# A change to a kernel

A Trainium2 kernel in Tile for eight cores. Each change is traced through the code before it is run; then its result is given, and at the end why.

## The inputs

From the reference program:

~~~python
kernel_name = 'mk_adaln_d1_jaxref_r4_1663d6'
~~~

The reference program's inputs, by name, type and shape, before any split over the cores:

~~~text
L0_attn_hidden_states: bfloat16 [2, 2048, 512]
L0_attn_in_proj_w: bfloat16 [2048, 512]
L0_attn_conv_w: bfloat16 [1024, 1, 4]
L0_attn_conv_b: bfloat16 [1024]
L0_attn_x_proj_w: bfloat16 [160, 1024]
L0_attn_dt_proj_w: bfloat16 [1024, 128]
L0_attn_dt_proj_b: bfloat16 [1024]
L0_attn_A_log: bfloat16 [1024, 16]
L0_attn_D: bfloat16 [1024]
L0_attn_out_proj_w: bfloat16 [512, 1024]
L0_ffn_factors: bfloat16 [8, 512, 512]
L0_ffn_bias: bfloat16 [512]
L0_c: bfloat16 [2, 512]
L0_wmod: bfloat16 [512, 3072]
~~~

## The kernel

This version passes the check below. Parts that the changes do not touch are left out, as marked.

~~~python
from contextlib import ExitStack
import numpy as np
import concourse.bass as bass
from concourse import mybir
BF = mybir.dt.bfloat16
F32 = mybir.dt.float32
AF = mybir.ActivationFunctionType
ALU = mybir.AluOpType
GROUPS = [list(range(8))]
W8 = ("core_a", "core_b", "hbm")
P = 128
NST = 16
EPS = 1e-5
NCH = 4
TC = 512
# ... lines 16 to 29 left out
def kernel(tc, ins, outs):
# ... lines 31 to 39 left out
    with ExitStack() as es:
        const = es.enter_context(tc.sbuf_pool(name="const", bufs=1))
        work = es.enter_context(tc.sbuf_pool(name="work", bufs=2))
        small = es.enter_context(tc.sbuf_pool(name="small", bufs=4))
        bcp = es.enter_context(tc.sbuf_pool(name="bcp", bufs=2))
        scp = es.enter_context(tc.sbuf_pool(name="scp", bufs=3))
        psm = es.enter_context(tc.psum_pool(name="psm", bufs=3))
        psb = es.enter_context(tc.psum_pool(name="psb", bufs=2))
        psy = es.enter_context(tc.psum_pool(name="psy", bufs=1))
# ... lines 49 to 51 left out
        def exchange(dst, src, **word):
            while open_colls:
                yield
            open_colls.append(1)
            ncoll[0] += 1
            with tc.collective(replica_groups=GROUPS, shared_outs=[dst], sems=1, stream=f"x{ncoll[0] % 4}") as cc:
                yield
                (recv,) = cc.sems
                inc = cc.remote_dma_broadcast_einops(dst, src, remote_sem=recv, **word)
                cc.wait_inc(recv, inc, acquire=[dst])
            open_colls.pop()
            yield
        def gather(dst, src, pat="R p f -> S p R f"):
            return exchange(dst, src, repeat=pat)
        def a2a(dst, src, pat="R p S f -> S p R f"):
            return exchange(dst, src, rearrange=pat)
        def run(g):
            for _ in g:
                pass
# ... lines 71 to 73 left out
        nc.scalar.activation(warm[:], zero1[:], AF.Silu)
        pid = nc.sync.partition_id()
        q = pid % 4
        identf = const.tile([P, P], F32, name="identf")
# ... lines 78 to 85 stand in the diff
            for par in range(2):
                nc.sync.dma_start(
# ... lines 88 to 93 stand in the diff
        x4 = x[0].rearrange("(c t) h -> c t h", c=NCH)
        t0 = (q * P + 509) % 512
        nc.sync.dma_start(out=xh[0:3, :], in_=x4[0, bass.ds(t0, 3), :])
# ... lines 97 to 111 stand in the diff
        nc.sync.dma_start(out=dtb[:], in_=ins["L0_attn_dt_proj_b"][:].rearrange("(p o) -> p o", o=1))
        alog = const.tile([P, NST], BF, name="alog")
# ... lines 114 to 121 stand in the diff
        nc.sync.dma_start(out=biasr[:], in_=ins["L0_ffn_bias"][:].rearrange("(o e) -> o e", o=1))
        epst = const.tile([P, 1], F32, name="epst")
        nc.gpsimd.memset(epst[:], EPS)
        nhalf = const.tile([P, 1], F32, name="nhalf")
        nc.gpsimd.memset(nhalf[:], -0.5)
        ident = const.tile([P, P], BF, name="ident")
        nc.vector.tensor_copy(ident[:], identf[:])
# ... lines 129 to 134 stand in the diff
            mvt = small.tile([P, 2], F32, name="mvt")
            nc.vector.bn_aggr(mvt[:rows], st[:rows])
            rs = small.tile([P, 1], F32, name="rs")
            if on_pool:
                ve = small.tile([P, 1], F32, name="ve")
                nc.gpsimd.tensor_tensor(out=ve[:rows], in0=mvt[:rows, 1:2], in1=epst[:rows], op=ALU.add)
                nc.gpsimd.tensor_tensor(out=rs[:rows], in0=ve[:rows], in1=nhalf[:rows], op=ALU.pow)
            else:
                lv = small.tile([P, 1], F32, name="ve")
                nc.scalar.activation(lv[:rows], mvt[:rows, 1:2], AF.Ln, bias=epst[:rows])
                nc.scalar.activation(rs[:rows], lv[:rows], AF.Exp, scale=-0.5)
            return mvt, rs
# ... lines 147 to 208 stand in the diff
                nc.vector.tensor_scalar(out=cdiag[:, i, :], in0=ident[:], scalar1=convwf[:, i:i + 1], scalar2=None, op0=ALU.mult)
            else:
# ... lines 211 to 216 stand in the diff
        m = const.tile([P, 24], F32, name="m")
# ... lines 218 to 243 stand in the diff
            return ap.rearrange("p t (j two) -> p t two j", two=2)
        def par_out(ap):
            return ap.rearrange("p t (two j) -> p t two j", two=2)
        def inproj(chs, e, ):
            nt = len(chs)
            pp = psm.tile([P, nt, w], F32, name="ph", tag="mm")
            for k in range(4):
                nc.tensor.matmul(pp[:], lhsT=WT[0][:, e, k * P:(k + 1) * P], rhs=hTs[chs][:, k, :, :], start=(k == 0), stop=(k == 3))
            return pp
        def evac_h(chs, e, pp, dve):
            hp = work.tile([P, len(chs), w], BF, name=f"hp{len(chs)}", bufs=3)
            if dve:
                nc.vector.tensor_copy(hp[:], pp[:])
            else:
                nc.scalar.activation(hp[:], pp[:], AF.Copy)
            return hp
        def conv(chs, e, hp, pool_, tag):
            pc = pool_.tile([P, len(chs), P], F32, name="pc", tag=tag)
            for t in range(4):
                nc.tensor.matmul(pc[:], lhsT=cdiag[:, e * 4 + t, :], rhs=hp[:, :, t:t + P], start=(t == 0), stop=(t == 3))
            return pc
        def evac_u(u, e, pc, silu):
            nc.scalar.activation(par_out(u[:, e]), deint(pc[:]), AF.Silu if silu else AF.Identity, bias=cbt[:, e:e + 1])
        def gate(chs, e):
            pp = psm.tile([P, len(chs), P], F32, name="pg", tag="mm")
            for k in range(4):
                nc.tensor.matmul(pp[:], lhsT=WT[1][:, e, k * P:(k + 1) * P], rhs=hTs[chs][:, k, :, 3:w], start=(k == 0), stop=(k == 3))
            return pp
# ... lines 272 to 278 stand in the diff
            return t[:].rearrange("p r t f -> p r (t f)")
        def xproj(chs, u):
            nt = len(chs)
            dl = work.tile([P, nt * P], BF, name="dl", bufs=1)
            bc = work.tile([32, nt * P], BF, name="bc", bufs=1)
            pd = psm.tile([P, nt, P], F32, name="pd", tag="mm")
            for e in range(8):
                nc.tensor.matmul(pd[:], lhsT=XPT[:, e, 0:P], rhs=u[:, e], start=(e == 0), stop=(e == 7))
            pb = psm.tile([32, nt, P], F32, name="pb", tag="mm")
            for e in range(8):
# ... lines 289 to 295 stand in the diff
            DLt = recv_tile(nt, f"DL{chs[0]}")
            yield from gather(fl(DLt), dl[:])
            BCd = nc.dram_tensor(f"BC{chs[0]}", [32, nt * 2, 8, 64], BF)
            yield from gather(BCd[:, :, :, :], bc[:].rearrange("p (t j) -> p t j", j=64), "R p t j -> S p t R j")
            for t, c in enumerate(chs):
                DL[c] = DLt[:, :, t, :]
                BC[c] = BCd[:, 2 * t:2 * t + 2, :, :].rearrange("n t r j -> n t (r j)")
        def send_u(chs, u):
            Ut = recv_tile(len(chs), f"U{chs[0]}")
            yield from a2a(fl(Ut), fl(u))
            for t, c in enumerate(chs):
                UA[c] = Ut[:, :, t, :]
        def send_g(chs, gt):
            Gt = recv_tile(len(chs), f"G{chs[0]}")
# ... lines 310 to 348 stand in the diff
        nc.tensor.transpose(tp[:], dtw[:], ident[:])
        dtwt = const.tile([P, P], BF, name="dtwt")
        nc.vector.tensor_copy(dtwt[:], tp[:])
        dtbf = const.tile([P, 1], F32, name="dtbf")
        nc.vector.tensor_copy(dtbf[:], dtb[:])
# ... lines 354 to 356 left out
        nc.vector.tensor_scalar(out=ddiag[:], in0=ident[:], scalar1=dvf[:], scalar2=None, op0=ALU.mult)
        nc.vector.tensor_scalar(out=aneg[:], in0=aneg[:], scalar1=-1.0, scalar2=None, op0=ALU.mult)
        def pview(ap):
            return ap.rearrange("p r (t j) -> p t r j", t=2)
        chunk = [dict() for _ in range(NCH)]
        def prep(c):
            d = chunk[c]
            U = pview(UA[c])
# ... lines 365 to 382 stand in the diff
            yield
            nc.vector.tensor_tensor(out=dt[:], in0=dt[:], in1=e1[:], op=ALU.add)
            dts = work.tile([P, TC], F32, name="dts")
            nc.vector.tensor_tensor(out=dts[:], in0=dt[:, 0, :], in1=dt[:, 1, :], op=ALU.add)
            dtu = work.tile([P, 2, TC], BF, name="dtu")
            nc.vector.tensor_tensor(out=dtu[:].rearrange("p t (r j) -> p t r j", j=64), in0=dt[:].rearrange("p t (r j) -> p t r j", j=64), in1=U, op=ALU.mult)
            d.update(dt=dt, dts=dts, dtu=dtu, U=U)
            yield
        def prep_q0(c):
            d = chunk[c]
            bs = small.tile([16, TC], BF, name="bs", bufs=1)
            nc.sync.dma_start(out=bs[:], in_=BC[c][0:16, 0, :])
            cs = small.tile([16, TC], BF, name="cs", bufs=1)
            nc.sync.dma_start(out=cs[:], in_=BC[c][16:32, 0, :])
            yield
            bcm = small.tile([16, TC], BF, name="bcm", bufs=1)
            nc.vector.tensor_tensor(out=bcm[:], in0=bs[:], in1=cs[:], op=ALU.mult)
            pq = psm.tile([P, TC], F32, name="pq", tag="mm")
            nc.tensor.matmul(pq[:], lhsT=onesb[:], rhs=bcm[:], start=True, stop=True)
            yield
            q0 = work.tile([P, TC], BF, name="q0")
# ... lines 404 to 414 stand in the diff
                normalize(xr[c][:], P, xn[:, t, :], sts[t])
            yield
            hT = hTs[chs]
            prev = None
            for k in range(5):
                cur = None
                if k < 4:
                    cur = psm.tile([P, nt, P], BF, name="tph", tag="mm")
                    for t in range(nt):
# ... lines 424 to 432 stand in the diff
            pps, hps, pcs = {}, {}, {}
# ... lines 434 to 467 stand in the diff
                cur = gate(gchs, e) if e < 8 else None
                if e > 0:
                    evac_g(gt, e - 1, prev, False)
                prev = cur
                yield
        def gates(gchs):
            gt = send_tile(len(gchs), f"g{gchs[0]}")
            yield from gate_raw(gchs, gt)
            f = gt[:].rearrange("p e t f -> p (e t f)")
            nc.scalar.activation(f, f, AF.Silu)
            yield
            yield from send_g(gchs, gt)
        wts = {}
        def out_prep():
            tp = psm.tile([P, 512], BF, name="tpo", tag="mm")
# ... lines 483 to 503 stand in the diff
                    nc.scalar.activation(dg[:], identf[:], AF.Copy, scale=gv[:, k:k + 1])
                    nc.tensor.matmul(rp[:, k * P:(k + 1) * P], lhsT=ones[:], rhs=dg[:], start=True, stop=True)
                yield
# ... lines 507 to 526 stand in the diff
            yield
            nc.sync.dma_start(out=WF, in_=WFd[:, :, :].rearrange("(k t) p e -> (t p) k e", t=2))
            yield
            br = const.tile([1, 512], BF, name="br")
            nc.vector.tensor_tensor(out=br[:], in0=biasr[:], in1=row[0:1, :], op=ALU.mult)
            for k in range(4):
# ... lines 533 to 543 stand in the diff
                nc.tensor.matmul(po[:], lhsT=YR[:, e, :], rhs=wts["WO"][:, e, :], start=False, stop=(e == 7))
            yield
            mvt, rs = ln_stats(po[:], P, True)
            yield
# ... lines 548 to 557 stand in the diff
            yield
            for k in range(4):
                nc.scalar.activation(h2[:, k, :], tp[:, k, :], AF.Identity, scale=cb1[:, k:k + 1], bias=sb[:, k:k + 1])
            yield
            nc.tensor.matmul(po[:], lhsT=onesb[0:1, :], rhs=wts["br"][:], start=False, stop=False, skip_group_check=True)
# ... lines 563 to 569 stand in the diff
            yield
            for b in range(2):
                for par in range(2):
                    nc.sync.dma_start(
# ... lines 574 to 580 stand in the diff
            if 2 * k < NG:
                c, n = divmod(2 * k, NST)
                Bts[k] = bcp.tile([P, 2, 2, TC], BF, name="Bt", tag="Bt")
                nc.sync.dma_start(out=Bts[k][:], in_=BC[c][n:n + 2].partition_broadcast(P))
        def load_c(k):
            if 2 * k < NG:
                c, n = divmod(2 * k, NST)
                Cts[k] = bcp.tile([P, 2, 2, TC], BF, name="Ct", tag="Ct")
                nc.sync.dma_start(out=Cts[k][:], in_=BC[c][16 + n:18 + n].partition_broadcast(P))
        def exps(g):
# ... lines 591 to 593 left out
            d = chunk[c]
            a01 = scp.tile([P, 2, TC], BF, name="a01", bufs=4)
            nc.scalar.activation(a01[:], d["dt"][:], AF.Exp, scale=aneg[:, n:n + 1])
            a2 = scp.tile([P, TC], F32, name="a2")
            nc.scalar.activation(a2[:], d["dts"][:], AF.Exp, scale=aneg[:, n:n + 1])
            As[g] = (a01, a2)
        def input_b(g):
# ... lines 601 to 603 left out
            b = scp.tile([P, 2, TC], BF, name="b")
            nc.vector.tensor_tensor(out=b[:], in0=chunk[c]["dtu"][:], in1=Bts[g // 2][:, g % 2], op=ALU.mult)
            Bs[g] = b
        def input_p(g):
# ... lines 608 to 612 left out
            pb2 = psb.tile([P, TC], F32, name="pb2")
# ... lines 614 to 616 left out
        def scan(g):
# ... lines 618 to 620 left out
            pb2 = Bs.pop(g)
# ... lines 622 to 625 left out
        def outputs(g):
            c, n = divmod(g, NST)
            s = S[n // 4]
            a01 = As.pop(g)[0]
            z = scp.tile([P, 2, TC], BF, name="z", bufs=4)
            Ct = Cts[g // 2]
            nc.gpsimd.tensor_tensor(out=z[:, 1, :].rearrange("p (b h) -> p b h", b=2), in0=s[:, n % 4, :, 1:H + 1],
                                    in1=Ct[:, g % 2, 1, :].rearrange("p (b h) -> p b h", b=2), op=ALU.mult)
            w_ = scp.tile([P, 2, H], BF, name="w")
            nc.vector.tensor_tensor(out=w_[:], in0=a01[:, 0, :].rearrange("p (b h) -> p b h", b=2), in1=s[:, n % 4, :, 0:H], op=ALU.mult)
            nc.gpsimd.tensor_tensor(out=z[:, 0, :], in0=w_[:].rearrange("p b h -> p (b h)"), in1=Ct[:, g % 2, 0, :], op=ALU.mult)
            if n % 4 == 3 and c < NCH - 1:
                nc.gpsimd.tensor_copy(s[:, :, :, 0:1], s[:, :, :, H:H + 1])
            Zs[g] = z
        def accumulate(g):
# ... lines 641 to 643 left out
            d = chunk[c]
            if n == 0:
                yps[c] = psy.tile([P, 2, TC], F32, name="yp")
                for par in range(2):
                    nc.tensor.matmul(yps[c][:, par, :], lhsT=ddiag[:], rhs=d["U"][:, par], start=True, stop=False)
                nc.tensor.matmul(yps[c][:, 0, :], lhsT=ident[:], rhs=d["q0"][:], start=False, stop=False)
            z = Zs.pop(g)
# ... lines 651 to 675 stand in the diff
        load_b(1)
        load_c(1)
        exps(0)
# ... lines 679 to 681 left out
        for g in range(NG):
            for start, rate, make in TASKS:
                if start == g:
                    tasks.append((rate, make()))
# ... lines 686 to 697 left out
            for t in list(tasks):
                for _ in range(t[0]):
                    if next(t[1], "end") == "end":
                        tasks.remove(t)
                        break
        for t in tasks:
            run(t[1])
# ... lines 705 to 708 stand in the diff
~~~

## The check

Each version is built for the chip and then run in the instruction-level simulator with its race detector on. The run must end, and the outputs must be finite and agree with the reference within bounds. A version can fail by a data race, a semaphore race, a deadlock, NaN or inf, wrong values, a read of memory that it has not written, or a refusal by the build. The simulator fills memory that was never written with NaN and refuses most reads of bytes that still belong to an earlier tile. Tile gives a tile its slot at its first write; tiles of one tag take their slots in the order in which the code first writes them, while other ready work may be reordered; a deadlock over slots is found when the kernel is built.

## Change 1, to the kernel above

~~~diff
--- before.py
+++ after.py
@@ -78,8 +78,6 @@
         nc.scalar.dma_start(out=identf[:], in_=ident_dram[:, :])
         cmod = const.tile([8, P], BF, name="cmod")
         nc.scalar.dma_start(out=cmod[:], in_=ins["L0_c"][:, :].rearrange("b (k p) -> (b k) p", p=P))
-        wmod = bcp.tile([P, 4, 384], BF, name="wmod", tag="Ct")
-        nc.scalar.dma_start(out=wmod[:], in_=ins["L0_wmod"][:, :].rearrange("(k p) n -> p k n", p=P))
         win = bcp.tile([P, 2, 512], BF, name="win", tag="Bt")
         xr = [const.tile([P, 512], BF, name=f"xr{c}") for c in range(NCH)]
         def load_x(c):
@@ -88,6 +86,8 @@
                     out=xr[c][par * 64:par * 64 + 64, :],
                     in_=x[0, bass.ds(q * P + c * TC, P), :].rearrange("(j two) h -> two j h", two=2)[par])
         nc.sync.dma_start(out=win[:, 0, :], in_=ins["L0_attn_in_proj_w"][bass.ds(pid * P, P), :])
+        wmod = bcp.tile([P, 4, 384], BF, name="wmod", tag="Ct")
+        nc.sync.dma_start(out=wmod[:], in_=ins["L0_wmod"][:, :].rearrange("(k p) n -> p k n", p=P))
         load_x(0)
         xh = const.tile([P, 512], BF, name="xh")
         nc.vector.memset(xh[:], 0.0)
@@ -97,15 +97,16 @@
         nc.sync.dma_start(out=xh[3:12, :], in_=x4[bass.ds((q + 3) // 4, 3), bass.ds(t0, 3), :])
         tab = const.tile([P, 4], F32, name="tab")
         nc.sync.dma_start(out=tab[:], in_=table_dram[bass.ds(pid, 1), :].rearrange("a b -> (a b)").partition_broadcast(P))
-        nc.sync.dma_start(out=win[:, 1, :], in_=ins["L0_attn_in_proj_w"][bass.ds(pid * P + 1024, P), :])
         convw = const.tile([P, 8, 4], BF, name="convw")
         nc.sync.dma_start(out=convw[:], in_=ins["L0_attn_conv_w"][:, :, :].rearrange("(k p) o t -> p k (o t)", p=P))
-        convb = const.tile([8, P], BF, name="convb")
-        nc.sync.dma_start(out=convb[:], in_=ins["L0_attn_conv_b"][:].rearrange("(k p) -> k p", p=P))
         wxp0 = const.tile([P, P], BF, name="wxp0")
         nc.sync.dma_start(out=wxp0[:], in_=ins["L0_attn_x_proj_w"][0:P, :])
         wxp1 = const.tile([32, P], BF, name="wxp1")
         nc.sync.dma_start(out=wxp1[:], in_=ins["L0_attn_x_proj_w"][P:160, :])
+        convb = const.tile([8, P], BF, name="convb")
+        nc.sync.dma_start(out=convb[:], in_=ins["L0_attn_conv_b"][:].rearrange("(k p) -> k p", p=P))
+        load_x(1)
+        nc.sync.dma_start(out=win[:, 1, :], in_=ins["L0_attn_in_proj_w"][bass.ds(pid * P + 1024, P), :])
         dtw = const.tile([P, P], BF, name="dtw")
         nc.sync.dma_start(out=dtw[:], in_=ins["L0_attn_dt_proj_w"][:, :])
         dtb = const.tile([P, 1], BF, name="dtb")
@@ -114,8 +115,8 @@
         nc.sync.dma_start(out=alog[:], in_=ins["L0_attn_A_log"][:, :])
         dvec = const.tile([P, 1], BF, name="dvec")
         nc.sync.dma_start(out=dvec[:], in_=ins["L0_attn_D"][:].rearrange("(p o) -> p o", o=1))
-        for c in range(1, NCH):
-            load_x(c)
+        load_x(2)
+        load_x(3)
         wout = const.tile([P, 4, P], BF, name="wout")
         nc.sync.dma_start(out=wout[:], in_=ins["L0_attn_out_proj_w"][:, :].rearrange("(k p) e -> p k e", p=P))
         biasr = const.tile([1, 512], BF, name="biasr")
@@ -129,6 +130,10 @@
         ones = const.tile([P, P], F32, name="ones")
         onesb = const.tile([16, P], BF, name="onesb")
         S = [const.tile([P, 4, 2, H + 2], BF, name=f"S{g}") for g in range(4)]
+        for g in range(4):
+            nc.gpsimd.memset(S[g][:, :, :, 0:1], 0.0)
+        nc.gpsimd.memset(onesb[:], 1.0)
+        nc.gpsimd.memset(ones[:], 1.0)
         def ln_stats(src, rows, on_pool):
             st = small.tile([P, 6], F32, name="st")
             nc.vector.bn_stats(st[:rows], src)
@@ -147,62 +152,53 @@
         def normalize(src, rows, dst, st):
             nc.vector.tensor_scalar(out=dst, in0=src, scalar1=st[0][:rows, 0:1], scalar2=st[1][:rows],
                                     op0=ALU.subtract, op1=ALU.mult)
+        WT = [const.tile([P, 8, 512], BF, name=f"WT{a}") for a in range(2)]
+        wt_my = [const.tile([P, 512], BF, name=f"wt_my{a}") for a in range(2)]
+        gW = gather(WT[0][:], wt_my[0][:])
+        next(gW)
+        def transpose_w(a):
+            tp = psm.tile([P, 512], BF, name="tpw", tag="mm")
+            for k in range(4):
+                nc.tensor.transpose(tp[:, k * P:(k + 1) * P], win[:, a, k * P:(k + 1) * P], ident[:])
+            return tp
+        ctp = psm.tile([P, 8], BF, name="ctp", tag="mm")
+        nc.tensor.transpose(ctp[:], cmod[:], ident[0:8, 0:8])
+        csil = const.tile([P, 8], BF, name="csil")
+        nc.scalar.activation(csil[:], ctp[:], AF.Silu)
+        tp0 = transpose_w(0)
+        nc.vector.tensor_copy(wt_my[0][:], tp0[:])
+        run(gW)
         mods = const.tile([P, 6], F32, name="mods")
         modall = const.tile([P, 8, 6], F32, name="modall")
         gmod = gather(modall[:], mods[:])
         next(gmod)
-        ctp = psm.tile([P, 8], BF, name="ctp", tag="mm")
-        nc.tensor.transpose(ctp[:], cmod[:], ident[0:8, 0:8])
-        csil = const.tile([P, 8], BF, name="csil")
-        nc.scalar.activation(csil[:], ctp[:], AF.Silu)
-        WT = [const.tile([P, 8, 512], BF, name=f"WT{a}") for a in range(2)]
-        wt_my = [const.tile([P, 512], BF, name=f"wt_my{a}") for a in range(2)]
-        def transpose_w(a):
-            tp = psm.tile([P, 512], BF, name="tpw", tag="mm")
-            for k in range(4):
-                nc.tensor.transpose(tp[:, k * P:(k + 1) * P], win[:, a, k * P:(k + 1) * P], ident[:])
-            return tp
-        tp0 = transpose_w(0)
         modp = psm.tile([P, 3, 2], F32, name="modp", tag="mm")
         for j in range(3):
             for k in range(4):
                 nc.tensor.matmul(modp[:, j, :], lhsT=wmod[:, k, j * P:(j + 1) * P],
                                  rhs=csil[:, k::4], start=(k == 0), stop=(k == 3))
-        nc.vector.tensor_copy(wt_my[0][:], tp0[:])
+        xn0 = work.tile([P, 512], BF, name="xn0", bufs=1)
+        st0 = ln_stats(xr[0][:], P, True)
         nc.vector.tensor_copy(mods[:], modp[:].rearrange("p j b -> p (j b)"))
         run(gmod)
-        gW = gather(WT[0][:], wt_my[0][:])
-        run(gW)
-        xnA = work.tile([P, 1, 512], BF, name="xnA", tag="e1", bufs=1)
-        st0 = ln_stats(xr[0][:], P, True)
         sth = ln_stats(xh[:], P, True)
+        normalize(xr[0][:], P, xn0[:], st0)
+        normalize(xh[:], P, xh[:], sth)
+        tx = psm.tile([P, 4, P], BF, name="tx", tag="mm")
+        for k in range(4):
+            nc.tensor.transpose(tx[:, k, :], xn0[:, k * P:(k + 1) * P], ident[:])
+        th = psm.tile([P, 4, 12], BF, name="th", tag="po", bufs=1)
+        for k in range(4):
+            nc.tensor.transpose(th[:, k, :], xh[0:12, k * P:(k + 1) * P], ident[0:12, 0:12])
+        pwarm = psy.tile([P, 2, TC], F32, name="pwarm", tag="yp")
+        for _ in range(14):
+            nc.tensor.matmul(pwarm[:, 0, :], lhsT=ident[:], rhs=xr[0][:], start=True, stop=True)
         XPT = const.tile([P, 8, 160], BF, name="XPT")
         xp_my = const.tile([P, 160], BF, name="xp_my")
         gX = gather(XPT[:], xp_my[:])
         next(gX)
-        normalize(xr[0][:], P, xnA[:, 0, :], st0)
-        normalize(xh[:], P, xh[:], sth)
-        xhn = xh
-        cbp = psm.tile([P, 8], BF, name="cbp", tag="mm")
-        nc.tensor.transpose(cbp[:], convb[:], ident[0:8, 0:8])
-        cbt = const.tile([P, 8], F32, name="cbt")
-        nc.vector.tensor_copy(cbt[:], cbp[:])
         convwf = const.tile([P, 32], F32, name="convwf")
         nc.vector.tensor_copy(convwf[:], convw[:].rearrange("p k t -> p (k t)"))
-        tpx = psm.tile([P, 160], BF, name="tpx", tag="mm")
-        nc.tensor.transpose(tpx[:, 0:P], wxp0[:], ident[:])
-        nc.tensor.transpose(tpx[:, P:160], wxp1[:], ident[0:32, 0:32])
-        nc.vector.tensor_copy(xp_my[:], tpx[:])
-        run(gX)
-        gG = gather(WT[1][:], wt_my[1][:])
-        next(gG)
-        tp1 = transpose_w(1)
-        nc.scalar.activation(wt_my[1][:], tp1[:], AF.Copy)
-        run(gG)
-        for g in range(4):
-            nc.gpsimd.memset(S[g][:, :, :, 0:1], 0.0)
-        nc.gpsimd.memset(onesb[:], 1.0)
-        nc.gpsimd.memset(ones[:], 1.0)
         cdiag = work.tile([P, 32, P], BF, name="cdiag", tag="OR", bufs=1)
         def conv_diag(i):
             if i % 8 < 4:
@@ -211,6 +207,17 @@
                 nc.scalar.activation(cdiag[:, i, :], ident[:], AF.Copy, scale=convwf[:, i:i + 1])
         for i in range(16):
             conv_diag(i)
+        tpx = psm.tile([P, 160], BF, name="tpx", tag="mm")
+        nc.tensor.transpose(tpx[:, 0:P], wxp0[:], ident[:])
+        nc.tensor.transpose(tpx[:, P:160], wxp1[:], ident[0:32, 0:32])
+        nc.vector.tensor_copy(xp_my[:], tpx[:])
+        run(gX)
+        cbp = psm.tile([P, 8], BF, name="cbp", tag="mm")
+        nc.tensor.transpose(cbp[:], convb[:], ident[0:8, 0:8])
+        cbt = const.tile([P, 8], F32, name="cbt")
+        nc.vector.tensor_copy(cbt[:], cbp[:])
+        gG = gather(WT[1][:], wt_my[1][:])
+        next(gG)
         mv3 = modall[:].rearrange("p r (j b) -> p (r j) b", b=2)
         mtmp = const.tile([P, 24], F32, name="mtmp")
         nc.vector.tensor_scalar(out=mtmp[:], in0=mv3[:, :, 0], scalar1=tab[:, 0:1], scalar2=None, op0=ALU.mult)
@@ -218,26 +225,25 @@
         nc.vector.scalar_tensor_tensor(out=m[:], in0=mv3[:, :, 1], scalar=tab[:, 1:2], in1=mtmp[:], op0=ALU.mult, op1=ALU.add)
         ca1 = const.tile([P, 4], F32, name="ca1")
         nc.vector.tensor_scalar(out=ca1[:], in0=m[:, 4:8], scalar1=1.0, scalar2=None, op0=ALU.add)
-        cb1 = const.tile([P, 4], F32, name="cb1")
-        nc.vector.tensor_scalar(out=cb1[:], in0=m[:, 16:20], scalar1=1.0, scalar2=None, op0=ALU.add)
         sa, sb = m[:, 0:4], m[:, 12:16]
         w = P + 3
         hTs = {(0,): const.tile([P, 4, 1, w], BF, name="hT0"),
                (1,): const.tile([P, 4, 1, w], BF, name="hT1"),
                (2, 3): const.tile([P, 4, 2, w], BF, name="hT2")}
-        th = psm.tile([P, 4, P], BF, name="th", tag="mm")
-        tx = psm.tile([P, 4, P], BF, name="tx", tag="mm")
-        for k in range(4):
-            nc.tensor.transpose(tx[:, k, :], xnA[:, 0, k * P:(k + 1) * P], ident[:])
-        for k in range(4):
-            nc.tensor.transpose(th[:, k, :], xhn[:, k * P:(k + 1) * P], ident[:])
-        thv = th[:, :, 0:12].rearrange("p k (c f) -> p k c f", f=3)
+        thv = th[:].rearrange("p k (c f) -> p k c f", f=3)
+        def modulate(eng_scalar, dst, src, k):
+            if eng_scalar:
+                nc.scalar.activation(dst, src, AF.Identity, scale=ca1[:, k:k + 1], bias=sa[:, k:k + 1])
+            else:
+                nc.vector.tensor_scalar(out=dst, in0=src, scalar1=ca1[:, k:k + 1], scalar2=sa[:, k:k + 1], op0=ALU.mult, op1=ALU.add)
+        def in_order(ap):
+            return ap.rearrange("p (j two) -> p two j", two=2)
+        def by_parity(ap):
+            return ap.rearrange("p (two j) -> p two j", two=2)
         h0 = hTs[(0,)]
         for k in range(4):
-            o_ = h0[:, k, 0, 3:w].rearrange("p (j two) -> p two j", two=2)
-            i_ = tx[:, k, :].rearrange("p (two j) -> p two j", two=2)
-            nc.vector.tensor_scalar(out=o_, in0=i_, scalar1=ca1[:, k:k + 1], scalar2=sa[:, k:k + 1], op0=ALU.mult, op1=ALU.add)
-            nc.scalar.activation(h0[:, k, :, 0:3], thv[:, k, 0:1, 0:3], AF.Identity, scale=ca1[:, k:k + 1], bias=sa[:, k:k + 1])
+            modulate(k % 2, in_order(h0[:, k, 0, 3:w]), by_parity(tx[:, k, :]), k)
+            modulate(not k % 2, h0[:, k, :, 0:3], thv[:, k, 0:1, :], k)
         nc.vector.tensor_scalar(out=h0[:, :, 0, 0:3], in0=h0[:, :, 0, 0:3], scalar1=tab[:, 2:3], scalar2=None, op0=ALU.mult)
         UA, GA, DL, BC = [None] * NCH, [None] * NCH, [None] * NCH, [None] * NCH
         def deint(ap):
@@ -272,7 +278,7 @@
         def evac_g(gt, e, pp, silu):
             nc.scalar.activation(par_out(gt[:, e]), deint(pp[:]), AF.Silu if silu else AF.Copy)
         def send_tile(nt, name):
-            return work.tile([P, 8, nt, P], BF, name=name, tag="ugs", bufs=2)
+            return work.tile([P, 8, nt, P], BF, name=name, tag=f"ugs{nt}", bufs=4 if nt == 1 else 1)
         def recv_tile(nt, name):
             return const.tile([P, 8, nt, P], BF, name=name)
         def fl(t):
@@ -289,7 +295,7 @@
                 nc.tensor.matmul(pb[:], lhsT=XPT[:, e, P:160], rhs=u[:, e], start=(e == 0), stop=(e == 7))
             yield
             nc.scalar.activation(dl[:], pd[:].rearrange("p t f -> p (t f)"), AF.Copy)
-            nc.vector.tensor_copy(bc[:], pb[:].rearrange("p t f -> p (t f)"))
+            nc.scalar.activation(bc[:], pb[:].rearrange("p t f -> p (t f)"), AF.Copy)
             yield dl, bc
         def send_dl_bc(chs, dl, bc):
             nt = len(chs)
@@ -310,39 +316,61 @@
             yield from a2a(fl(Gt), fl(gt))
             for t, c in enumerate(chs):
                 GA[c] = Gt[:, :, t, :]
-        c0 = (0,)
+        def front_now(chs, u, act_h, side):
+            pps, hps, pcs = {}, {}, {}
+            pps[0] = inproj(chs, 0)
+            for e in range(9):
+                if e < 7:
+                    pps[e + 1] = inproj(chs, e + 1)
+                if e < 8:
+                    hps[e] = evac_h(chs, e, pps.pop(e), not (act_h and e % 2))
+                    side(e)
+                    pcs[e] = conv(chs, e, hps.pop(e), psb, "pb2")
+                if e > 0:
+                    evac_u(u, e - 1, pcs.pop(e - 1), True)
+        def rest_of_diag(e):
+            if e < 4:
+                for i in range(16 + 4 * e, 20 + 4 * e):
+                    conv_diag(i)
+        c0, c1 = (0,), (1,)
         u0 = send_tile(1, "u0")
-        pps, hps, pcs = {}, {}, {}
-        pps[0] = inproj(c0, 0)
-        for e in range(9):
-            if e < 7:
-                pps[e + 1] = inproj(c0, e + 1)
-            if e < 8:
-                hps[e] = evac_h(c0, e, pps.pop(e), e % 2 == 0)
-                if e < 4:
-                    for i in range(16 + 4 * e, 20 + 4 * e):
-                        conv_diag(i)
-                pcs[e] = conv(c0, e, hps.pop(e), psb, "pb2")
-            if e > 0:
-                evac_u(u0, e - 1, pcs.pop(e - 1), True)
+        front_now(c0, u0, True, rest_of_diag)
+        st1 = ln_stats(xr[1][:], P, True)
+        xn1 = work.tile([P, 512], BF, name="xn0", bufs=1)
+        normalize(xr[1][:], P, xn1[:], st1)
+        xg = xproj(c0, u0)
+        next(xg)
+        tp1 = transpose_w(1)
+        nc.vector.tensor_copy(wt_my[1][:], tp1[:])
+        run(gG)
         su = send_u(c0, u0)
         next(su)
-        xg = xproj(c0, u0)
-        next(xg)
         dl, bc = next(xg)
         run(su)
         run(send_dl_bc(c0, dl, bc))
+        tx1 = psm.tile([P, 4, P], BF, name="tx", tag="mm")
         for k in range(4):
-            nc.vector.tensor_scalar(out=hTs[(1,)][:, k, :, 0:3], in0=thv[:, k, 1:2, 0:3], scalar1=ca1[:, k:k + 1], scalar2=sa[:, k:k + 1], op0=ALU.mult, op1=ALU.add)
-            nc.vector.tensor_scalar(out=hTs[(2, 3)][:, k, :, 0:3], in0=thv[:, k, 2:4, 0:3], scalar1=ca1[:, k:k + 1], scalar2=sa[:, k:k + 1], op0=ALU.mult, op1=ALU.add)
-        g0 = send_tile(1, "g0")
-        pgs = {}
-        for e in range(9):
-            if e < 8:
-                pgs[e] = gate(c0, e)
-            if e > 0:
-                evac_g(g0, e - 1, pgs.pop(e - 1), True)
-        run(send_g(c0, g0))
+            nc.tensor.transpose(tx1[:, k, :], xn1[:, k * P:(k + 1) * P], ident[:])
+        for k in range(4):
+            modulate(0, hTs[c1][:, k, :, 0:3], thv[:, k, 1:2, :], k)
+            modulate(1, in_order(hTs[c1][:, k, 0, 3:w]), by_parity(tx1[:, k, :]), k)
+        u1 = send_tile(1, "u1")
+        front_now(c1, u1, False, lambda e: None)
+        for k in range(4):
+            modulate(0, hTs[(2, 3)][:, k, :, 0:3], thv[:, k, 2:4, :], k)
+        nc.vector.tensor_scalar(out=m[:, 16:20], in0=m[:, 16:20], scalar1=1.0, scalar2=None, op0=ALU.add)
+        cb1 = m[:, 16:20]
+        gvs = {}
+        for nm, i0 in (("ga", 8), ("gb", 20)):
+            g_ = m[:, i0:i0 + 4]
+            sg = const.tile([P, 4], F32, name=nm + "s")
+            nc.vector.tensor_scalar(out=sg[:], in0=g_, scalar1=0.0, scalar2=2.0, op0=ALU.is_ge, op1=ALU.mult)
+            ab = const.tile([P, 4], F32, name=nm + "a")
+            nc.vector.scalar_tensor_tensor(out=ab[:], in0=g_, scalar=-1.0, in1=g_, op0=ALU.mult, op1=ALU.max)
+            nc.vector.tensor_scalar(out=ab[:], in0=ab[:], scalar1=0.25, scalar2=None, op0=ALU.max)
+            gv = const.tile([P, 4], F32, name=nm + "v")
+            nc.vector.scalar_tensor_tensor(out=gv[:], in0=sg[:], scalar=-1.0, in1=ab[:], op0=ALU.add, op1=ALU.mult)
+            gvs[nm] = gv
         aneg = const.tile([P, NST], F32, name="aneg")
         nc.scalar.activation(aneg[:], alog[:], AF.Exp)
         tp = psm.tile([P, P], BF, name="tpd", tag="mm")
@@ -365,18 +393,16 @@
             DLv = pview(DL[c])
             dt = work.tile([P, 2, TC], F32, name="dt")
             e1 = work.tile([P, 2, TC], F32, name="e1", bufs=1)
-            pds = []
             for par in range(2):
                 pd = psm.tile([P, TC], F32, name="pdt", tag="mm")
                 nc.tensor.matmul(pd[:], lhsT=dtwt[:], rhs=DLv[:, par], start=True, stop=True)
-                pds.append(pd)
-            yield
-            for par in range(2):
-                nc.scalar.activation(e1[:, par, :], pds[par][:], AF.Abs, bias=dtbf[:])
+                yield
+                nc.scalar.activation(e1[:, par, :], pd[:], AF.Abs, bias=dtbf[:])
                 if c > 0:
-                    nc.scalar.activation(dt[:, par, :], pds[par][:], AF.Relu, bias=dtbf[:])
+                    nc.scalar.activation(dt[:, par, :], pd[:], AF.Relu, bias=dtbf[:])
                 else:
-                    nc.vector.tensor_scalar(out=dt[:, par, :], in0=pds[par][:], scalar1=dtbf[:], scalar2=0.0, op0=ALU.add, op1=ALU.max)
+                    nc.vector.tensor_scalar(out=dt[:, par, :], in0=pd[:], scalar1=dtbf[:], scalar2=0.0, op0=ALU.add, op1=ALU.max)
+            yield
             nc.scalar.activation(e1[:], e1[:], AF.Exp, scale=-1.0)
             nc.scalar.activation(e1[:], e1[:], AF.Ln, bias=1.0)
             yield
@@ -404,11 +430,12 @@
             nc.vector.tensor_tensor(out=q0[:], in0=pq[:], in1=d["dtu"][:, 0, :], op=ALU.mult)
             d["q0"] = q0
             yield
-        def front(chs, gchs):
+        def front(chs):
             nt = len(chs)
             sts = []
             for c in chs:
                 sts.append(ln_stats(xr[c][:], P, True))
+                yield
             yield
             xn = work.tile([P, nt, 512], BF, name="xn", bufs=1)
             for t, c in enumerate(chs):
@@ -424,9 +451,7 @@
                         nc.tensor.transpose(cur[:, t, :], xn[:, t, k * P:(k + 1) * P], ident[:])
                 if k > 0:
                     for t in range(nt):
-                        o_ = hT[:, k - 1, t, 3:w].rearrange("p (j two) -> p two j", two=2)
-                        i_ = prev[:, t, :].rearrange("p (two j) -> p two j", two=2)
-                        nc.scalar.activation(o_, i_, AF.Identity, scale=ca1[:, k - 1:k], bias=sa[:, k - 1:k])
+                        modulate(1, in_order(hT[:, k - 1, t, 3:w]), by_parity(prev[:, t, :]), k - 1)
                 prev = cur
                 yield
             u = send_tile(nt, f"u{chs[0]}")
@@ -434,34 +459,34 @@
             for e in range(10):
                 if 1 <= e <= 8:
                     hps[e - 1] = evac_h(chs, e - 1, pps.pop(e - 1), False)
+                if e >= 3:
+                    evac_u(u, e - 3, pcs.pop(e - 3), False)
+                if e < 8:
+                    pps[e] = inproj(chs, e)
                 if e >= 2:
                     pcs[e - 2] = conv(chs, e - 2, hps.pop(e - 2), psm, "mm")
-                if e < 8:
-                    pps[e] = inproj(chs, e)
-                if e >= 3:
-                    evac_u(u, e - 3, pcs.pop(e - 3), False)
                 yield
             evac_u(u, 7, pcs.pop(7), False)
-            gt = None
-            if gchs:
-                gt = send_tile(len(gchs), f"g{gchs[0]}")
-                yield from gate_raw(gchs, gt)
-            f = u[:].rearrange("p e t f -> p (e t f)")
-            nc.scalar.activation(f, f, AF.Silu)
-            if gt is not None:
-                f = gt[:].rearrange("p e t f -> p (e t f)")
+            yield
+            for t_ in [u] + [graw[x_] for x_ in (c0, c1)]:
+                f = t_[:].rearrange("p e t f -> p (e t f)")
                 nc.scalar.activation(f, f, AF.Silu)
             yield
-            su = send_u(chs, u)
-            next(su)
+            yield from send_g(c0, graw[c0])
             xg = xproj(chs, u)
             next(xg)
             yield
             dl, bc = next(xg)
-            yield from su
+            yield
+            yield from send_u(chs, u)
             yield from send_dl_bc(chs, dl, bc)
-            if gt is not None:
-                yield from send_g(gchs, gt)
+            yield from send_g(c1, graw[c1])
+        def send1():
+            yield
+            dl, bc = next(xg1)
+            yield
+            yield from send_dl_bc(c1, dl, bc)
+            yield from send_u(c1, u1)
         def gate_raw(gchs, gt):
             prev = None
             for e in range(9):
@@ -483,21 +508,14 @@
             for k in range(4):
                 nc.tensor.transpose(tp[:, k * P:(k + 1) * P], wout[:, k, :], ident[:])
             yield
-            wo_my = work.tile([P, 512], BF, name="wo_my", bufs=1)
+            wo_my = work.tile([P, 512], BF, name="wo_my", tag="xn0", bufs=1)
             nc.scalar.activation(wo_my[:], tp[:], AF.Copy)
             WOF = const.tile([P, 12, 512], BF, name="WOF")
             WO, WF = WOF[:, 0:8], WOF[:, 8:12]
             yield from gather(WO, wo_my[:])
             wts.update(WO=WO, WF=WF)
-            def gate_row(nm, i0):
-                sg = const.tile([P, 4], F32, name=nm + "s")
-                nc.vector.tensor_scalar(out=sg[:], in0=m[:, i0:i0 + 4], scalar1=0.0, scalar2=2.0, op0=ALU.is_ge, op1=ALU.mult)
-                ab = const.tile([P, 4], F32, name=nm + "a")
-                nc.scalar.activation(ab[:], m[:, i0:i0 + 4], AF.Abs)
-                nc.vector.tensor_scalar(out=ab[:], in0=ab[:], scalar1=0.25, scalar2=None, op0=ALU.max)
-                gv = const.tile([P, 4], F32, name=nm + "v")
-                nc.vector.scalar_tensor_tensor(out=gv[:], in0=sg[:], scalar=-1.0, in1=ab[:], op0=ALU.add, op1=ALU.mult)
-                yield
+            def gate_row(nm):
+                gv = gvs[nm]
                 rp = psm.tile([P, 512], F32, name="rp", tag="mm")
                 for k in range(4):
                     dg = work.tile([P, P], F32, name="dg")
@@ -507,20 +525,20 @@
                 row = work.tile([P, 512], BF, name=nm + "row", bufs=1)
                 nc.scalar.activation(row[:], rp[:], AF.Copy)
                 yield row
-            for row in gate_row("ga", 8):
+            for row in gate_row("ga"):
                 yield
             for e in range(8):
                 nc.gpsimd.tensor_tensor(out=WO[:, e, :], in0=WO[:, e, :], in1=row[:], op=ALU.mult)
                 yield
             fac = work.tile([64, 8, 512], BF, name="fac", tag="OR", bufs=1)
             nc.sync.dma_start(out=fac[:], in_=ins["L0_ffn_factors"][:, :, :].rearrange("r p e -> p r e"))
-            for row in gate_row("gb", 20):
+            for row in gate_row("gb"):
                 yield
             pf = psm.tile([64, 512], F32, name="pf", tag="mm")
             for r in range(8):
                 nc.tensor.matmul(pf[:], lhsT=ident[0:64, 0:64], rhs=fac[:, r, :], start=(r == 0), stop=(r == 7))
             yield
-            wf_my = work.tile([64, 512], BF, name="wf_my", bufs=1)
+            wf_my = work.tile([64, 512], BF, name="wf_my", tag="xn0", bufs=1)
             nc.scalar.activation(wf_my[:], pf[:], AF.Copy, scale=float(8 ** -0.5))
             WFd = nc.dram_tensor("WFd", [8, 64, 512], BF)
             yield from gather(WFd[:, :, :], wf_my[:], "R p f -> S R p f")
@@ -533,11 +551,12 @@
                 nc.gpsimd.tensor_tensor(out=WF[:, k, :], in0=WF[:, k, :], in1=row[:], op=ALU.mult)
                 yield
             wts.update(br=br)
+        def send_y(c):
+            YR = work.tile([P, 8, P], BF, name="YR")
+            chunk[c]["YR"] = YR
+            yield from a2a(YR[:], chunk[c]["ys"][:])
         def out_phase(c):
-            ys = chunk[c]["ys"]
-            YR = work.tile([P, 8, P], BF, name="YR")
-            yield from a2a(YR[:], ys[:])
-            yield
+            YR = chunk[c]["YR"]
             po = psm.tile([P, 512], F32, name="po", tag="po", bufs=1)
             nc.tensor.matmul(po[:], lhsT=ident[:], rhs=xr[c][:], start=True, stop=False)
             for e in range(8):
@@ -548,10 +567,10 @@
             nm = small.tile([P, 1], F32, name="nm")
             nc.vector.scalar_tensor_tensor(out=nm[:], in0=mvt[:, 0:1], scalar=-1.0, in1=rs[:], op0=ALU.mult, op1=ALU.mult)
             yield
-            xn2 = work.tile([P, 512], BF, name="xn2")
+            xn2 = work.tile([P, 512], BF, name="xn2", bufs=1)
             nc.scalar.activation(xn2[:], po[:], AF.Identity, scale=rs[:], bias=nm[:])
             yield
-            h2 = work.tile([P, 4, P], BF, name="h2")
+            h2 = work.tile([P, 4, P], BF, name="h2", bufs=1)
             tp = psm.tile([P, 4, P], BF, name="tp2", tag="mm")
             for k in range(4):
                 nc.tensor.transpose(tp[:, k, :], xn2[:, k * P:(k + 1) * P], ident[:])
@@ -563,7 +582,7 @@
             for k in range(4):
                 nc.tensor.matmul(po[:], lhsT=h2[:, k, :], rhs=wts["WF"][:, k, :], start=False, stop=(k == 3), skip_group_check=True)
             yield
-            ot = work.tile([P, 512], BF, name="ot")
+            ot = work.tile([P, 512], BF, name="ot", bufs=1)
             nc.scalar.activation(ot[:], po[:], AF.Copy)
             OR = work.tile([P, 8, 512], BF, name="OR", tag="OR", bufs=1)
             yield from gather(OR[:], ot[:])
@@ -574,7 +593,18 @@
                         out=out[b, c * TC:(c + 1) * TC, :].rearrange("(q j two) h -> two j q h", q=4, two=2)[par],
                         in_=OR[par * 64:par * 64 + 64, 4 * b:4 * b + 4, :])
             yield
-        run(prep(0))
+        pg0 = prep(0)
+        for _ in range(4):
+            next(pg0)
+        graw = {}
+        for chs in (c0, c1):
+            graw[chs] = send_tile(1, f"g{chs[0]}")
+            for e in range(8):
+                pp = gate(chs, e)
+                nc.vector.tensor_copy(par_out(graw[chs][:, e]), deint(pp[:]))
+        run(pg0)
+        xg1 = xproj(c1, u1)
+        next(xg1)
         run(prep_q0(0))
         Bts, Cts, As, Bs, Zs, yps = {}, {}, {}, {}, {}, {}
         def load_b(k):
@@ -651,25 +681,28 @@
             for par in (1, 0):
                 nc.tensor.matmul(yps[c][:, par, :], lhsT=ident[:], rhs=z[:, par, :], start=False, stop=(n == NST - 1))
         def finish_y(c):
-            ys = work.tile([P, 8, P], BF, name="ys")
+            ys = work.tile([P, 8, P], BF, name="ys", bufs=1)
             nc.vector.tensor_tensor(out=pview(ys[:]), in0=yps[c][:].rearrange("p t (r j) -> p t r j", j=64), in1=pview(GA[c]), op=ALU.mult)
             chunk[c]["ys"] = ys
         LAG = 3
         tasks = []
         TASKS = [
-            (0, 3, lambda: front((1,), ())),
-            (10, 1, lambda: prep(1)),
-            (13, 1, lambda: prep_q0(1)),
-            (13, 3, lambda: front((2, 3), (1,))),
-            (16, 2, out_prep),
-            (26, 1, lambda: prep(2)),
-            (28, 1, lambda: out_phase(0)),
-            (30, 1, lambda: prep_q0(2)),
-            (31, 1, lambda: gates((2, 3))),
-            (41, 1, lambda: out_phase(1)),
-            (42, 1, lambda: prep(3)),
-            (46, 1, lambda: prep_q0(3)),
-            (51, 1, lambda: out_phase(2)),
+            (0, 2, send1),
+            (0, 2, lambda: front((2, 3))),
+            (7, 1, lambda: prep(1)),
+            (12, 1, lambda: prep_q0(1)),
+            (18, 1, out_prep),
+            (19, 1, lambda: send_y(0)),
+            (20, 1, lambda: gates((2, 3))),
+            (24, 1, lambda: prep(2)),
+            (29, 1, lambda: prep_q0(2)),
+            (35, 1, lambda: send_y(1)),
+            (36, 1, lambda: out_phase(0)),
+            (40, 1, lambda: prep(3)),
+            (45, 1, lambda: prep_q0(3)),
+            (48, 1, lambda: out_phase(1)),
+            (51, 1, lambda: send_y(2)),
+            (55, 2, lambda: out_phase(2)),
         ]
         load_b(0)
         load_c(0)
@@ -705,4 +738,5 @@
         for g in range(NG - LAG, NG):
             accumulate(g)
         finish_y(NCH - 1)
+        run(send_y(NCH - 1))
         run(out_phase(NCH - 1))
~~~

### Trace

**Step 1. Hunks in order.**
- wmod (bcp tag "Ct") moves from the scalar to the sync queue; `load_x(1)`, convb and win[:,1] are reordered.
- S, onesb and ones memsets move up.
- Prologue: gW opens first, then gmod, gX, gG; xn0 is a new work tag (bufs=1); th becomes [P,4,12] in psm tag "po"; pwarm uses psy tag "yp".
- cb1 becomes an in-place update of m[:,16:20]; `modulate`, `in_order` and `by_parity` are new.
- send_tile: tags ugs1 (bufs 4) and ugs2 (bufs 1). bc is evacuated on ScalarE.
- `front_now` runs for c0 and c1; gvs are computed early.
- prep yields inside its par loop; front is reordered; `send1` and `send_y` are new.
- wo_my and wf_my take tag xn0; xn2, h2, ot and ys go to bufs=1.
- graw is filled before the loop; TASKS is new; the tail adds `run(send_y(NCH - 1))`.

**Step 2. Collectives in the prologue.** `while open_colls: yield` would spin for ever in `run` if another exchange stayed open. The order is next(gW), run(gW), next(gmod), run(gmod), next(gX), run(gX), next(gG), front_now(c0), next(xg), run(gG), next(su), next(xg), run(su), run(send_dl_bc). Neither `next(xg)` is an exchange. Only one is ever open, and each source is written before its run: wt_my[0], mods, xp_my, and wt_my[1] by `nc.vector.tensor_copy(wt_my[1][:], tp1[:])`.

**Step 3. PSUM "mm", three slots, prologue.** Write order: ctp, tp0, modp, tx, tpx, cbp, then inproj. tx needs ctp's slot, freed by the Silu. tpx takes tp0's, freed by the copy to wt_my[0]. cbp takes modp's, freed by the mods copy. inproj 0 takes tx's or an earlier free slot; tx is read by modulate, which needs only m. No reader waits on a later tile. In front_now two pps are live; conv uses psb's two slots, with evac_u(e-1) after conv(e). xproj's pd and pb plus tp1 make three, and tp1 is read at once.

**Step 4. Banks.** mm 3, po 1, pb2 2, yp 2 (two fp32 banks): eight. Does th hold "po" past the first po? Its last read is `modulate(0, hTs[(2, 3)][:, k, :, 0:3], thv[:, k, 2:4, :], k)`, before the loop; the first po is at g=36. pwarm is never read, and its 14 matmuls are on one engine into one bank with start and stop each; yps[0] comes after.

**Step 5. th layout.** Transposes of 2-byte elements write pairs as 4-byte words, as the Trainium skill's PSUM page states. Each run is 12 elements starting at byte 24k: even length, 4-byte aligned, so elements land in place. Input xh[0:12] with ident[0:12,0:12] gives [128,12]; thv has three per chunk, and the shapes [P,1,3] and [P,2,3] match hTs.

**Step 6. cdiag.** conv(e) reads 4e to 4e+3. Entries 0-15 precede; side(0) writes 16-19 before conv(0), and conv(4) reads them; side(3) writes 28-31, read by conv(7). The c1 front uses a no-op side with all 32 written.

**Step 7. Send tiles.** ugs1: u0, u1, g0, g1 fill four slots, with no reuse. ugs2: u2, then g2 at g=20; u2's last read is send_u in front, near g=13. SBUF: ugs grows from 8192 to 12288 bytes; xn0 replaces two 1024-byte tiles; xn2, h2 and ot give back 1024 each and ys 2048. The net is a decrease.

**Step 8. front((2,3)) and send1 at rate 2.** front counts 3 yields, normalise 4, hT 9, convolutions 19, evac 20, Silu 21, g0 22-23, xproj 24-25, U 26-27, DL 28-29, BC 30-31, g1 32-33. Call n falls at g=(n-1)//2, so g1 closes at g=16. send1: next(xg1) on call 2, DL 3-4, BC 5-6, U 7-8, set on 9, thus g=4. No overlap: front first needs a collective at g=10. prep(1) at g=7 finds UA[1] and DL[1]; prep(2) at 24 finds chunk 2. GA[0] is set at g=11, GA[1] at 16.

**Step 9. mm slots held across yields.** Before the loop xg1 holds pd and pb, and pq is third; send1's second call evacuates them at g=0. front in its convolution phase holds pps[e] and pcs[e-2]; prep(1) from g=7 now holds one pd, not two. That is three, and the evacuations are on other engines with inputs ready.

**Step 10. prep timing.** Six yields: prep(1) at g=7 stores dtu on call 6 at g=12; prep_q0(1) reads it on call 3 at g=14. prep(2): 24 to 29, q0 at 31. prep(3): 40 to 45, q0 at 47. Each precedes g=16, 32, 48. For prep(0), four nexts reach the yield after Ln; run finishes it.

**Step 11. Does out_phase(0) read wts["br"] before it exists?** out_prep starts at 18: transposes g18, gather opens g19 and closes g20, ga row g21-22, eight WO products g23-30, gb row g31-32, pf g33, WFd gather g34-35, bare yield g36, WF load g37, four WF products g38-41, `wts.update(br=br)` at g42. out_phase(0) starts at 36: po g36, statistics g37, nm g38, xn2 g39, transposes g40, h2 g41, br matmul g42. Both fall in g=42, but out_prep is earlier in the list, so br exists and WF is already scaled. A single delay would give a KeyError, so contention must be checked.

**Step 12. Contention.** At g=19 out_prep precedes send_y(0) in the list and opens first; send_y(0) yields, opens at 20, closes at 21. gates: nine raw yields g20-28, Silu g29, send_g g30-31. out_prep opens at g34 with nothing open and closes at g35 before send_y(1), later in the list, opens. out_prep is never delayed.

**Step 13. send_y and late phases.** chunk[0]["ys"] is needed at g=19. The calling lines are left out; psy has one slot and LAG is 3, so chunk 0's finish likely precedes accumulate(16), whose place is g=19. YR with two slots: YR(2) at 51 follows out_phase(0)'s read at 36; YR(3) follows out_phase(1)'s. ys(1) follows the send of ys(0) at g=21. out_phase(1) copies po to ot at g=55, listed before out_phase(2), which writes po at g=55. OR: out_phase(1) issues its stores at g58 before out_phase(2)'s gather opens there. All tasks end before g=64, so no `run` meets another's open exchange.

**Step 14. Values.** gv = (2·[g>=0] - 1)·max(|g|, 0.25); max(-g, g) equals the old Abs. m[:,16:20] is incremented once, after m's other uses of those columns, and sb is columns 12-15. xn1 reuses xn0 after its transposes; wo_my and wf_my follow in code order. The tag OR sequence is cdiag (last read near g=9), fac at g31, OR at g43.

**Step 15. Weighing.** No fault was found. The tightest new access is `rhs=wts["br"][:]` at g=42, closed by `wts.update(br=br)` in the same trip of an earlier-listed task. Remaining doubt lies in left-out loop lines and the collective's internals. The forecast is a pass.

Verdict before the run: it passes the check (chance of passing: 80 in 100).

### Result

The version passed the check.

## Why change 1 passed

A near version deadlocked:

~~~text
concourse.bass_interp.DeadlockException: Deadlock detected!
Tile ph_1160 (needed by I-1161, InstMatmult from kernel.py::253) is waiting for a slot of tag 'mm' of pool 'psm' (bufs=3); all of that tag's slots are held by pc_1155, pdt_1127, pdt_1129.
Tile Ct_1261 (needed by I-1262, InstDMACopy from kernel.py::616) is waiting for a slot of tag 'Ct' (without tag= or offset=, a tile's tag is its name) of pool 'bcp' (bufs=2); all of that tag's slots are held by Ct_1095, Ct_1198.
If the tiles on a line above must be live at the same time, raise bufs= for their tag or give some of them another tag.
[cut]
~~~

From that version to this one (the hunks that bear on the fault; 5 others are left out):

~~~diff
--- before.py
+++ after.py
@@ -390,16 +394,14 @@
             dt = work.tile([P, 2, TC], F32, name="dt")
             e1 = work.tile([P, 2, TC], F32, name="e1", bufs=1)
-            pds = []
             for par in range(2):
                 pd = psm.tile([P, TC], F32, name="pdt", tag="mm")
                 nc.tensor.matmul(pd[:], lhsT=dtwt[:], rhs=DLv[:, par], start=True, stop=True)
-                pds.append(pd)
-            yield
-            for par in range(2):
-                nc.scalar.activation(e1[:, par, :], pds[par][:], AF.Abs, bias=dtbf[:])
+                yield
+                nc.scalar.activation(e1[:, par, :], pd[:], AF.Abs, bias=dtbf[:])
                 if c > 0:
-                    nc.scalar.activation(dt[:, par, :], pds[par][:], AF.Relu, bias=dtbf[:])
+                    nc.scalar.activation(dt[:, par, :], pd[:], AF.Relu, bias=dtbf[:])
                 else:
-                    nc.vector.tensor_scalar(out=dt[:, par, :], in0=pds[par][:], scalar1=dtbf[:], scalar2=0.0, op0=ALU.add, op1=ALU.max)
+                    nc.vector.tensor_scalar(out=dt[:, par, :], in0=pd[:], scalar1=dtbf[:], scalar2=0.0, op0=ALU.add, op1=ALU.max)
+            yield
             nc.scalar.activation(e1[:], e1[:], AF.Exp, scale=-1.0)
             nc.scalar.activation(e1[:], e1[:], AF.Ln, bias=1.0)
@@ -458,10 +460,10 @@
                 if 1 <= e <= 8:
                     hps[e - 1] = evac_h(chs, e - 1, pps.pop(e - 1), False)
+                if e >= 3:
+                    evac_u(u, e - 3, pcs.pop(e - 3), False)
+                if e < 8:
+                    pps[e] = inproj(chs, e)
                 if e >= 2:
                     pcs[e - 2] = conv(chs, e - 2, hps.pop(e - 2), psm, "mm")
-                if e < 8:
-                    pps[e] = inproj(chs, e)
-                if e >= 3:
-                    evac_u(u, e - 3, pcs.pop(e - 3), False)
                 yield
             evac_u(u, 7, pcs.pop(7), False)
~~~

It could most easily have broken in the three "mm" slots while `front((2, 3))` convolves and `prep(1)` starts at g=7.

The near version wrote both `pdt` tiles before its `yield`. front's trip wrote `conv` (e-2), then `inproj` (e), and only then emitted `evac_u` (e-3). Across a yield that is two front tiles plus two `pdt`: four tiles for three slots. The message shows it: "all of that tag's slots are held by pc_1155, pdt_1127, pdt_1129", with ph_1160, written in `inproj`, waiting.

By this version's counts (the near version's TASKS are not printed), ph_1160 is likely e=7 at g=8. The readers that would free the holders, `evac_u` (5) and the `AF.Abs`/`AF.Relu` pair, all stand on ScalarE after `evac_h` of that same ph. That closes the cycle if ScalarE keeps code order (likely; the message does not print it). The Ct line is likely a consequence.

Now each `pd` is read before the next is written, and `evac_u` precedes `inproj` and `conv`. Two front tiles plus one `pd` make three. The three slots come from the code and the message; that a slot is released only after its tile's last reader is how Tile works. The near version gives no program.

On a chip. No chip run of this version is shown, and a pass in the simulator leaves that open.

The trace in hindsight. The forecast was right. Step 9 decided it: "one pd, not two. That is three". It leaves out the other changed hunk, `evac_u` emitted ahead of `inproj` and `conv`; without it the code writes two more front tiles in a trip before it emits the reader of `pc` (e-3). The message lists only one `pc` among the holders, so it does not show that third front tile as held, and no run shown separates the two hunks.

The recounts agree: front's calls give g1 closing at g=16, `prep` has six yields, `wts.update(br=br)` and the br matmul both fall at g=42, and the ugs tags take 12288 bytes.

Step 13 rested on left-out lines for when `finish_y` runs; the pass settles that for the simulator, along with Step 15's doubt about the collectives.

To carry over. When generators sharing one PSUM tag are re-timed, count the tiles each holds across its yields, and check that on one engine no reader that frees a slot stands behind a reader of the tile waiting for that slot.
